# Expert block: residual and second bias seeded in the fc2 accumulation banks, with the gate division folded into the layer norm's epsilon

A Trainium2 kernel in raw Bass, reviewed for correctness before it was run.

## The reference

~~~python
import numpy as np
import jax
import jax.numpy as jnp
def _softmax(x, axis=-1):
    return jax.nn.softmax(x, axis=axis)
def _gelu(x):
    return jax.nn.gelu(x, approximate=True)
def _silu(x):
    return jax.nn.silu(x)
def _sigmoid(x):
    return jax.nn.sigmoid(x)
def _layernorm(x, axis=-1, eps=1e-05):
    m = jnp.mean(x, axis=axis, keepdims=True)
    v = jnp.var(x, axis=axis, keepdims=True)
    return (x - m) / jnp.sqrt(v + eps)
def _scatter_add(tgt, idx, src, axis=0):
    return tgt.at[idx].add(src)
def _segment_sum(src, seg, n):
    return jax.ops.segment_sum(src, seg, n)
kernel_name = 'mk_decoder_postln_d1_seqx_r4_defcd9'
def setup_inputs(seed: int=0):
    np.random.seed(seed)
    _w = jnp.asarray
    def _rec_inputs():
        import jax
        import jax.numpy as jnp
        _rk = jax.random.key(seed)
        x = -0.0002928 + 1 * jax.random.normal(jax.random.fold_in(_rk, 1), (16, 100, 256), jnp.float32)
        _lenS = 100 - jax.random.randint(jax.random.fold_in(_rk, 7), (16,), 0, max(1, 100 // 4) + 1, jnp.int32)
        _lenS2 = 361 - jax.random.randint(jax.random.fold_in(_rk, 8), (16,), 0, max(1, 361 // 4) + 1, jnp.int32)
        _ctx_1024P = jax.random.normal(jax.random.fold_in(_rk, 11), (16, 16, 256), jnp.float32)
        _ctx_1024c = jax.random.dirichlet(jax.random.fold_in(_rk, 511), 0.3 * jnp.ones((16,), jnp.float32), (16, 361))
        _ctx_1024t = jnp.einsum('bsk,bkd->bsd', _ctx_1024c, _ctx_1024P)
        _ctx_1024t = _ctx_1024t * jax.lax.rsqrt(jnp.mean(jnp.square(_ctx_1024t)) + 1e-12) * 0.953939
        ctx_1024 = -1.39393e-06 + 0.999914 * (_ctx_1024t + 0.3 * jax.random.normal(jax.random.fold_in(_rk, 611), (16, 361, 256), jnp.float32))
        return (x, ctx_1024, _lenS2)
    x, ctx_1024, _lenS2 = _rec_inputs()
    def _L0_attn_setup():
        import jax, jax.numpy as jnp
        import numpy as np
        D_MODEL = 256
        N_HEADS = 16
        HEAD_DIM = D_MODEL // N_HEADS
        SCALE = HEAD_DIM ** (-0.5)
        def apply_rotary(x):
            seq_len = x.shape[-2]
            freqs = 10000.0 ** (jnp.arange(0, HEAD_DIM, 2.0, dtype=jnp.float32) / HEAD_DIM)
            t = jnp.arange(seq_len, dtype=jnp.float32)
            angles = t[:, None] * freqs[None, :]
            sin = jnp.sin(angles)[None, None]
            cos = jnp.cos(angles)[None, None]
            x1, x2 = (x[..., ::2], x[..., 1::2])
            return jnp.concatenate([x1 * cos - x2 * sin, x2 * cos + x1 * sin], axis=-1)
        key = jax.random.key(seed)
        ks = jax.random.split(key, 5)
        B, T = (2, 512)
        std = D_MODEL ** (-0.5)
        return {'x': jax.random.normal(ks[0], (B, T, D_MODEL), dtype=jnp.float32), 'qkv_w': jax.random.normal(ks[1], (D_MODEL, 3 * D_MODEL), dtype=jnp.float32) * std, 'qkv_b': jnp.zeros((3 * D_MODEL,), dtype=jnp.float32), 'out_w': jax.random.normal(ks[2], (D_MODEL, D_MODEL), dtype=jnp.float32) * std, 'out_b': jnp.zeros((D_MODEL,), dtype=jnp.float32)}
    _L0_attn_all = _L0_attn_setup()
    _L0_attn_in = {k: v for k, v in _L0_attn_all.items() if k in ('qkv_w', 'qkv_b', 'out_w', 'out_b')}
    del _L0_attn_all
    def _L0_xattn_setup():
        import jax, jax.numpy as jnp
        import numpy as np
        import math
        B, S, DM, H, DK, DV = (2, 512, 256, 16, 64, 64)
        NEG = -1000000.0
        key = jax.random.key(seed)
        ks = jax.random.split(key, 12)
        inp = {'queries': jax.random.normal(ks[0], (B, S, DM), jnp.float32), 'keys': jax.random.normal(ks[1], (B, S, DM), jnp.float32), 'values': jax.random.normal(ks[2], (B, S, DM), jnp.float32), 'WQ': jax.random.normal(ks[3], (H, DM, DK), jnp.float32) / math.sqrt(DM), 'bQ': jax.random.normal(ks[4], (H, DK), jnp.float32) * 0.02, 'WK': jax.random.normal(ks[5], (H, DM, DK), jnp.float32) / math.sqrt(DM), 'bK': jax.random.normal(ks[6], (H, DK), jnp.float32) * 0.02, 'WV': jax.random.normal(ks[7], (H, DM, DV), jnp.float32) / math.sqrt(DM), 'bV': jax.random.normal(ks[8], (H, DV), jnp.float32) * 0.02, 'WO': jax.random.normal(ks[9], (H * DV, DM), jnp.float32) / math.sqrt(H * DV), 'bO': jax.random.normal(ks[10], (DM,), jnp.float32) * 0.02, 'source_seq_len': jax.random.randint(ks[11], (B,), 1, S + 1).astype(jnp.int64)}
        return inp
    _L0_xattn_all = _L0_xattn_setup()
    _L0_xattn_in = {k: v for k, v in _L0_xattn_all.items() if k in ('WQ', 'bQ', 'WK', 'bK', 'WV', 'bV', 'WO', 'bO')}
    del _L0_xattn_all
    def _L0_ffn_setup():
        import jax, jax.numpy as jnp
        import numpy as np
        B, S, D, E, F = (2, 512, 256, 14, 512)
        key = jax.random.key(seed)
        k = jax.random.split(key, 4)
        h = jax.random.normal(k[0], (B, S, D), dtype=jnp.float32)
        router_w = jax.random.normal(k[1], (D, E), dtype=jnp.float32) * 0.02
        w1 = jax.random.uniform(k[2], (E, D, F), dtype=jnp.float32, minval=-1.0, maxval=1.0) * float(np.sqrt(6.0 / D))
        w2 = jax.random.uniform(k[3], (E, F, D), dtype=jnp.float32, minval=-1.0, maxval=1.0) * float(np.sqrt(6.0 / F))
        b1 = jnp.zeros((E, F), dtype=jnp.float32)
        b2 = jnp.zeros((E, D), dtype=jnp.float32)
        return {'h': h, 'router_w': router_w, 'w1': w1, 'b1': b1, 'w2': w2, 'b2': b2}
    _L0_ffn_all = _L0_ffn_setup()
    _L0_ffn_in = {k: v for k, v in _L0_ffn_all.items() if k in ('router_w', 'w1', 'b1', 'w2', 'b2')}
    del _L0_ffn_all
    return {'x': x, 'ctx_1024': ctx_1024, '_lenS2': _lenS2, 'L0_attn_qkv_w': _L0_attn_in['qkv_w'], 'L0_attn_qkv_b': _L0_attn_in['qkv_b'], 'L0_attn_out_w': _L0_attn_in['out_w'], 'L0_attn_out_b': _L0_attn_in['out_b'], 'L0_xattn_WQ': _L0_xattn_in['WQ'], 'L0_xattn_bQ': _L0_xattn_in['bQ'], 'L0_xattn_WK': _L0_xattn_in['WK'], 'L0_xattn_bK': _L0_xattn_in['bK'], 'L0_xattn_WV': _L0_xattn_in['WV'], 'L0_xattn_bV': _L0_xattn_in['bV'], 'L0_xattn_WO': _L0_xattn_in['WO'], 'L0_xattn_bO': _L0_xattn_in['bO'], 'L0_ffn_router_w': _L0_ffn_in['router_w'], 'L0_ffn_w1': _L0_ffn_in['w1'], 'L0_ffn_b1': _L0_ffn_in['b1'], 'L0_ffn_w2': _L0_ffn_in['w2'], 'L0_ffn_b2': _L0_ffn_in['b2']}
def reference(x, ctx_1024, _lenS2, L0_attn_qkv_w, L0_attn_qkv_b, L0_attn_out_w, L0_attn_out_b, L0_xattn_WQ, L0_xattn_bQ, L0_xattn_WK, L0_xattn_bK, L0_xattn_WV, L0_xattn_bV, L0_xattn_WO, L0_xattn_bO, L0_ffn_router_w, L0_ffn_w1, L0_ffn_b1, L0_ffn_w2, L0_ffn_b2):
    import jax
    import jax.numpy as jnp
    def _L0_attn_ref(x, qkv_w, qkv_b, out_w, out_b):
        import jax, jax.numpy as jnp
        import numpy as np
        D_MODEL = 256
        N_HEADS = 16
        HEAD_DIM = D_MODEL // N_HEADS
        SCALE = HEAD_DIM ** (-0.5)
        def apply_rotary(x):
            seq_len = x.shape[-2]
            freqs = 10000.0 ** (jnp.arange(0, HEAD_DIM, 2.0, dtype=jnp.float32) / HEAD_DIM)
            t = jnp.arange(seq_len, dtype=jnp.float32)
            angles = t[:, None] * freqs[None, :]
            sin = jnp.sin(angles)[None, None]
            cos = jnp.cos(angles)[None, None]
            x1, x2 = (x[..., ::2], x[..., 1::2])
            return jnp.concatenate([x1 * cos - x2 * sin, x2 * cos + x1 * sin], axis=-1)
        B, T, D = x.shape
        qkv = x @ qkv_w + qkv_b
        q, k, v = jnp.split(qkv, 3, axis=-1)
        def to_heads(a):
            return a.reshape(B, T, N_HEADS, HEAD_DIM).transpose(0, 2, 1, 3)
        q, k, v = (to_heads(q), to_heads(k), to_heads(v))
        q = apply_rotary(q)
        k = apply_rotary(k)
        scores = jnp.einsum('bhqd,bhkd->bhqk', q, k) * SCALE
        weights = jax.nn.softmax(scores, axis=-1)
        attn = jnp.einsum('bhqk,bhkd->bhqd', weights, v)
        attn = attn.transpose(0, 2, 1, 3).reshape(B, T, D)
        return attn @ out_w + out_b
    def _L0_xattn_ref(queries, keys, values, WQ, bQ, WK, bK, WV, bV, WO, bO, source_seq_len):
        import jax, jax.numpy as jnp
        import numpy as np
        import math
        B, S, DM, H, DK, DV = (2, 512, 256, 16, 64, 64)
        NEG = -1000000.0
        Bq, Sq, _ = queries.shape
        Sk = keys.shape[1]
        Q = jnp.einsum('bsd,hdk->bhsk', queries, WQ) + bQ[None, :, None, :]
        K = jnp.einsum('btd,hdk->bhtk', keys, WK) + bK[None, :, None, :]
        V = jnp.einsum('btd,hdv->bhtv', values, WV) + bV[None, :, None, :]
        scores = jnp.einsum('bhsk,bhtk->bhst', Q, K) / math.sqrt(Q.shape[-1])
        causal_ok = jnp.arange(Sk)[None, :] <= jnp.arange(Sq)[:, None]
        pad_ok = jnp.arange(Sk)[None, :] < source_seq_len[:, None]
        allowed = causal_ok[None, None, :, :] & pad_ok[:, None, None, :]
        attn = jax.nn.softmax(jnp.where(allowed, scores, NEG), axis=-1)
        heads = jnp.einsum('bhst,bhtv->bhsv', attn, V)
        concat = heads.transpose(0, 2, 1, 3).reshape(Bq, Sq, -1)
        return concat @ WO + bO
    def _L0_ffn_ref(h, router_w, w1, b1, w2, b2):
        import jax, jax.numpy as jnp
        import numpy as np
        B, S, D, E, F = (2, 512, 256, 14, 512)
        Bb, Ss, Dd = h.shape
        x = h.reshape(-1, Dd)
        logits = x @ router_w
        assignments = jnp.argmax(logits, axis=-1)
        probs = jax.nn.softmax(logits, axis=-1)
        weights = jnp.take_along_axis(probs, assignments[:, None], axis=1)[:, 0]
        hid = jnp.einsum('nd,edf->nef', x, w1) + b1
        hid = jax.nn.gelu(hid, approximate=False)
        all_out = jnp.einsum('nef,efd->ned', hid, w2) + b2
        sel = jnp.take_along_axis(all_out, assignments[:, None, None], axis=1)[:, 0, :]
        moe_out = (sel * weights[:, None]).reshape(Bb, Ss, Dd)
        return moe_out
    x = _layernorm(x + _L0_attn_ref(x, L0_attn_qkv_w, L0_attn_qkv_b, L0_attn_out_w, L0_attn_out_b), axis=-1)
    x = _layernorm(x + _L0_xattn_ref(x, ctx_1024, ctx_1024, L0_xattn_WQ, L0_xattn_bQ, L0_xattn_WK, L0_xattn_bK, L0_xattn_WV, L0_xattn_bV, L0_xattn_WO, L0_xattn_bO, _lenS2), axis=-1)
    x = _layernorm(x + _L0_ffn_ref(x, L0_ffn_router_w, L0_ffn_w1, L0_ffn_b1, L0_ffn_w2, L0_ffn_b2), axis=-1)
    return x
_drawn_inputs = setup_inputs
def setup_inputs(seed=0):
    import zlib
    import numpy as np
    out = dict(_drawn_inputs(seed))
    spreads = {'L0_attn_qkv_b': (0.0, 0.1),
     'L0_attn_out_b': (0.0, 0.1),
     'L0_ffn_b1': (0.0, 0.669),
     'L0_ffn_b2': (0.0, 0.668)}
    factors = {'L0_xattn_bQ': 5.932, 'L0_xattn_bK': 8.0}
    for name, (base, spread) in spreads.items():
        noise = np.random.default_rng([zlib.crc32(name.encode()), seed]).standard_normal(out[name].shape)
        drawn = base * np.exp(spread * noise) if base else spread * noise
        out[name] = jnp.asarray(drawn.astype(out[name].dtype))
    for name, factor in factors.items():
        out[name] = (out[name] * factor).astype(out[name].dtype)
    return out
~~~

## The kernel before

This version passed the check below.

Parts that the change does not touch are left out, as marked.

~~~python
from contextlib import ExitStack
import numpy as np
import concourse.bass as bass
from concourse import mybir
F32 = mybir.dt.float32
F32R = mybir.dt.float32r
BF16 = mybir.dt.bfloat16
I32 = mybir.dt.int32
ALU = mybir.AluOpType
ACT = mybir.ActivationFunctionType
AX_X = mybir.AxisListType.X
B, T, D = 16, 100, 256
TK = 361
H = 16
HD = D // H
DK = 64
DC = H * DK
NE, F = 14, 512
P = 128
KC = D // P
GB = 2
NG = B // GB
GT = GB * T
UH = 4
UW = UH * T
UB = H // UH
PAIRS = DC // P
EB = 6
MORE = (B * T - 1) // P
ET = -(-(NE + MORE) // EB)
SLOTS = 4
XS = 4
YS = 4
NEG = -1.0e6
EPS = 1e-5
OUT_OF_RANGE = 4096
CAP = P * (MORE + 1)
ROW = D + 2
Y2S = 4
INSERTED = 2
LR = 4
INSERT_FROM = 10
FILL = 3
OB = 2
KB = 2
KM = 512 // (KB * T)
CTS = 1
TT = 125
NT = -(-B * T // TT)
RT = 4 * TT
QT = 2 * TT
NQ = -(-B * T // QT)
# ... lines 53 to 65 left out
STEPS = """
# ... lines 67 to 234 left out
PLAN = steps_of(STEPS)
PROJECTIONS = ("xT", "qk", "v", "qkT", "cT", "K", "out", "yT", "V", "Q", "wo", "rT", "logits", "rank", "vb", "wr_sum")
PIECES = {"qk": (0, 1), "v": (0, 1), "out": (2,), "K": (3, 4), "V": (5, 6), "wo": (9, 10), "vb": (9, 10)}
EITHER = ("qkT_out", "yT_out", "K_out", "Q_out", "rT_out", "V_out")
# ... lines 239 to 270 left out
def plain(step):
    return (step[0][:-2],) + step[1:] if step[0][:-2] in EITHER else step
def banks_in_turn(plan, count):
    bank_of, held_by, free = {}, {}, [(-1, p, None) for p in range(count)]
    held = {}
# ... lines 276 to 284 left out
def product(pair):
    return ("pv",) + ((pair[0], pair[1], 1) if pair[0] == "s" else tuple(pair[:3]))
def scored(step):
    _, side, b, c = step
    return [(side, b, 0), (side, b, 1)] if side == "s" else [(side, b, c)]
class Waits:
    def __init__(self, engine):
# ... lines 292 to 297 left out
def post_ln_decoder(nc, x, ctx, lens, qkv_w, qkv_b, out_w, out_b, WQ, bQ, WK, bK, WV, bV, WO, bO,
                    router_w, w1, b1, w2, b2, out):
    freqs = np.power(np.float32(10000.0), np.arange(0, HD, 2, dtype=np.float32) / np.float32(HD)).astype(np.float32)
    angles = (np.arange(T, dtype=np.float32)[:, None] * freqs[None, :]).astype(np.float32)
    cos, sin = np.cos(angles).astype(np.float32), np.sin(angles).astype(np.float32)
    turns = np.concatenate([cos, cos, -sin, sin], axis=1)
    rotary_table = np.concatenate([turns[(TT * j + np.arange(TT)) % T] for j in range(RT // TT)], axis=1)
    later = (np.arange(TT)[None, :] > np.arange(TT)[:, None]).astype(np.float32)
    later_twice = np.zeros((2, DK, 2, T), np.float32)
    later_twice[:, :, 0] = later[0:DK, 0:T]
    later_twice[:, 0:T - DK, 1] = later[DK:T, 0:T]
    own_head = HD ** -0.5 * (np.arange(P)[:, None] // HD % 2 == np.arange(2)[None, :]).astype(np.float32)
    def const(name, a):
        return nc.inline_tensor(np.ascontiguousarray(a, np.float32), name=name).ap()
    c_ident = const("c_ident", np.eye(P))
    c_rotary = const("c_rotary", rotary_table)
    c_later = const("c_later", later)
    c_later_twice = const("c_later_twice", later_twice.reshape(P, 2 * T))
    c_iota = const("c_iota", np.tile(np.arange(P), (P, 1)))
    c_own = const("c_own", own_head)
    c_less = const("c_less", np.tile(np.arange(NE) - P, (TT, 1)))
    c_experts_before = const("c_experts_before", np.tile(np.triu(np.ones((NE, NE)), 1).T.reshape(1, -1), (P, 1)))
    c_token = nc.inline_tensor(np.ascontiguousarray(np.arange(TT)[:, None] + TT * np.arange(NT)[None, :], np.int32), name="c_token").ap()
    empty_row = np.zeros((P, ROW), np.float32)
    empty_row[:, D + 1:] = np.full((P, 1), OUT_OF_RANGE, np.int32).view(np.float32)
    c_empty = const("c_empty", empty_row)
    c_filled = const("c_filled", np.tile(P * (1 + np.arange(MORE))[None, :], (P, 1)))
    ctx_mean = nc.dram_tensor("ctx_mean", [B, T, D], F32, kind="Internal").ap()
    rows = nc.dram_tensor("expert_rows", [(NE + 1) * CAP, ROW], F32, kind="Internal").ap()
    bank_of, bank_held_by = banks_in_turn(PLAN, 2)
    pairs = [pair for s in PLAN if s[0] == "scores" for pair in scored(s)]
    pair_place = {pair: k for k, pair in enumerate(pairs)}
    units = [pair + (u,) for pair in pairs for u in range(2)]
    unit_place = {unit: k for k, unit in enumerate(units)}
    top = ExitStack()
    with top:
        def sem(name):
            return top.enter_context(nc.semaphore(name))
        def psum(name, dt=F32):
            return top.enter_context(nc.psum_tensor(name, [P, 512], dt))
        def sb(name, shape, dt=F32, stack=top):
            return stack.enter_context(nc.sbuf_tensor(name, shape, dt))
        bank = [psum(f"bank{k}") for k in range(8)]
        ident = sb("ident", [P, P])
        iota = sb("iota", [P, P])
        xs = sb("xs", [P, XS, D])
        half_power = sb("half_power", [P, 1])
        logits_all = sb("logits_all", [TT, LR, NE])
        y2 = sb("y2", [TT, Y2S, ROW])
        token_id = sb("token_id", [TT, NT], I32)
        less = sb("less", [TT, NE])
# ... lines 349 to 352 left out
        logit_exp = sb("logit_exp", [TT, 2, NE])
        gate_sum = sb("gate_sum", [TT, NT])
        candidate = sb("candidate", [TT, 2, NE])
        first_top = sb("first_top", [TT, NT])
# ... lines 357 to 367 left out
        W_K = sb("W_K", [P, 2 * KC * DC], F32R, over_weights)
        W_V = sb("W_V", [P, 2 * KC * DC], F32R, over_weights)
        W_Q = sb("W_Q", [P, KC, DC], F32, over_weights)
        W_O = sb("W_O", [P, 2 * PAIRS * D], F32R, over_weights)
# ... lines 372 to 392 left out
        with att:
# ... lines 394 to 444 left out
            stats = ab("stats", [TT, 2, 6])
            waiter = ab("waiter", [1, 2])
            fixed_mark = ab("fixed_mark", [1, B])
            unfixed_mark = ab("unfixed_mark", [1, B])
# ... lines 449 to 518 left out
            def copy_of(unit):
                for kind, s in copied.items():
                    if (kind,) + unit in s.place:
                        return s.at((kind,) + unit)
            def values_there(b, c, t=None):
                k = 2 * (b % 2) + c
                parts = sum(len(tiles_of(n)) for n in range(b % 2, b, 2)) + (len(tiles_of(b)) if t is None else t - tiles_of(b)[0] + 1)
# ... lines 526 to 559 left out
            def ready_to_take(wait, kind, step):
# ... lines 561 to 568 left out
                elif kind == "rT":
                    wait(*projected.at(("logits", n - 1) if n else ("wr_sum", 0)))
                elif kind == "K":
                    if step[1] >= 2:
# ... lines 573 to 627 left out
            N_SMALL = 4 * 16
            N_KV = 16
            N_ROUTE = 10 * 16
            N_LATE = 5 * 16
            @block.sync
            def _(sp):
# ... lines 634 to 676 left out
                ):
                    sp.dma_start(dst, src, allow_slow_non_contiguous=True).then_inc(kv_in, 16)
                for k in (5, 6):
                    load_piece(k)
# ... lines 681 to 688 left out
                ):
                    sp.dma_start(dst, src, allow_slow_non_contiguous=True).then_inc(late_in, 16)
                for k in (7, 8):
                    load_piece(k)
# ... lines 693 to 698 left out
                for c, i, u in np.ndindex(2, 2, 2):
                    sp.dma_start(v_bias[i * DK:(i + 1) * DK, c * UH + 2 * u:c * UH + 2 * u + 2], bias_by_head[c, i, u],
                                 allow_slow_non_contiguous=True).then_inc(route_in, 16)
                sp.dma_start(Wr[:, :, :], router_w.rearrange("(c p) e -> p c e", p=P), allow_slow_non_contiguous=True).then_inc(route_late_in, 16)
                def do(step):
                    kind, n = step[0], step[-1]
# ... lines 705 to 727 left out
                under_Q = DC * KC // D
                sp.dma_start(b2r[:, 0:under_Q, :], b2.rearrange("(o e) d -> o e d", o=1)[:, 0:under_Q, :].broadcast_to([P, under_Q, D])).then_inc(b2_in, 16)
                wait(*projected.at(("wo", NT - 1)))
                sp.dma_start(b2r[:, under_Q:NE, :], b2.rearrange("(o e) d -> o e d", o=1)[:, under_Q:NE, :].broadcast_to([P, NE - under_Q, D])).then_inc(b2_in, 16)
            @block.gpsimd
            def _(pool):
                wait = Waits(pool)
                def check(b):
                    wait(lens_in, 16)
                    length = pool.value_load(len_row[0:1, b:b + 1])
                    with pool.If(length <= 0):
# ... lines 739 to 749 left out
                        pool.wait_ge(step, 5 * b + 3)
                        pool.partition_all_reduce(fix_a[:, :], fix_b[:, :], P, bass.bass_isa.ReduceOp.add).then_inc(step, 1)
                        pool.wait_ge(step, 5 * b + 4)
                        pool.tensor_scalar(fix_b[:, :], fix_a[:, :], 1.0 / TK, 0.0, ALU.mult, ALU.add).then_inc(step, 1)
                        pool.wait_ge(step, 5 * b + 5)
                        pool.dma_start(ctx_mean[b], fix_b[0:T, :]).then_inc(dma, 16)
# ... lines 756 to 766 left out
                def do(step):
# ... lines 768 to 784 left out
                    elif kind == "hot_p":
                        make_hot(pool, wait, n, biased, step)
                    elif kind == "keys_p":
                        wait(small_in, N_SMALL)
# ... lines 789 to 810 left out
                    elif kind == "scatter":
# ... lines 812 to 818 left out
                        pool.indirect_dma_start(out=rows, out_offset=bass.IndirectOffsetOnAxis(ap=place_i[0:size(n), n:n + 1], axis=0),
                                                in_=y2[0:size(n), n % Y2S, :], in_offset=None).then_inc(scattered[n % Y2S], 16)
                for step in PLAN:
                    do(step)
            @block.scalar
            def _(act):
# ... lines 825 to 830 left out
                def do(step):
# ... lines 832 to 894 left out
                    elif kind == "o_hi":
# ... lines 896 to 899 left out
                        if tile_under(b) >= 0:
                            wait(*projected.at(("out" if side == "s" else "wo", tile_under(b))))
                        for to, t in parts_in_ring(T * b, T, QT):
                            if side == "s":
# ... lines 904 to 918 left out
            def _(dve):
                wait = Waits(dve)
                took = taken_by["vector"]
                def do(step):
# ... lines 923 to 1035 left out
                    elif kind == "added":
                        side = step[1]
                        s, made = (0, "out") if side == "s" else (1, "wo")
                        wait(*projected.at((made, n)))
                        wait(*biased.at(("bias", side, n)))
                        residual = (xs[0:size(n), n % XS, :], y1[0:size(n), n % YS, :])[s]
                        took.mark(dve.tensor_tensor(residual, pj_bank[bank_of[made, n]][0:size(n), 0:D], residual, ALU.add), step)
                    elif kind == "stats":
# ... lines 1044 to 1050 left out
                        wait(*ln_stats.at(step))
                        dve.tensor_copy(waiter[0:1, s:s + 1], stats[0:1, s, 0:1])
                        ln_mean.mark(dve.bn_aggr(mean_var[0:w, s, :], stats[0:w, s, :]), step)
                        wait(*ln_mean.at(step))
# ... lines 1055 to 1075 left out
                    elif kind == "top":
                        tiles = pair_of_tiles(n)
                        w, two = slice(0, size(tiles[0])), slice(tiles[0], tiles[-1] + 1)
                        for t in tiles:
                            wait(*took.at(("logits_out", t)))
                        dve.tensor_reduce(top_logit[w, two], logits_all[w, tiles[0] % LR:tiles[-1] % LR + 1, :], AX_X, ALU.max).then_inc(top_ready, 1)
                    elif kind == "scale":
                        wait(top_ready, n + 1)
# ... lines 1084 to 1096 left out
                    elif kind == "choose":
                        tiles = pair_of_tiles(n)
                        k, w, two = len(tiles), slice(0, size(tiles[0])), slice(tiles[0], tiles[-1] + 1)
                        wait(route_in, N_ROUTE)
                        wait(top_ready, n + 1)
                        for j, t in enumerate(tiles):
                            i = dve.scalar_tensor_tensor(out=candidate[w, j, :], in0=logits_all[w, t % LR, :], scalar=top_logit[w, t:t + 1], in1=less[w, :],
                                                         op0=ALU.is_ge, op1=ALU.mult)
                        i.then_inc(candidate_ready, 1)
                        wait(candidate_ready, n + 1)
                        dve.tensor_reduce(first_top[w, two], candidate[w, 0:k, :], AX_X, ALU.min).then_inc(first_ready, 1)
                        wait(first_ready, n + 1)
                        if n:
                            wait(*projected.at(("rank", n - 1)))
                            wait(*took.at(("place", n - 1)))
                        if size(tiles[0]) < TT or k < 2:
                            dve.memset(chosen[:, :, :], 0.0).then_inc(first_ready, 1)
                            wait(first_ready, n + 2)
                        dve.tensor_scalar(first_row[w, two], first_top[w, two], float(P), float(CAP), ALU.add, ALU.mult)
                        i = dve.tensor_tensor(chosen[w, 0:k, :], candidate[w, 0:k, :], first_top[w, two].unsqueeze(2).broadcast_to([size(tiles[0]), k, NE]), ALU.is_equal)
                        chosen_ready.mark(i, step)
                    elif kind == "count":
                        at = 2 * (n % 2)
                        wait(route_set, 3)
                        wait(*chosen_ready.at(("choose", n)))
                        if n:
                            wait(*counted.at(("count", n - 1)))
                            wait(*projected.at(("rank", n - 1)))
                        dve.tensor_tensor(so_far[:, at + 1, :], so_far[:, at, :], chosen[:, 0, :], ALU.add).then_inc(count_step, 1)
                        wait(count_step, n + 1)
                        counted.mark(dve.tensor_tensor(so_far[:, (at + 2) % 4, :], so_far[:, at + 1, :], chosen[:, 1, :], ALU.add), step)
                    elif kind == "place":
                        tiles = pair_of_tiles(n)
                        k, w, two = len(tiles), slice(0, size(tiles[0])), slice(tiles[0], tiles[-1] + 1)
                        slot = tiles[0] % Y2S
                        wait(*gate_ready.at(("gate", n)))
                        for t in tiles:
                            wait(*id_ready.at(("id", t)))
                        dve.reciprocal(y2[w, slot:slot + k, D], gate_sum[w, two])
                        wait(*projected.at(("rank", n)))
                        for j, t in enumerate(tiles):
                            i = dve.scalar_tensor_tensor(out=place_part[w, j, :], in0=pj_bank[bank_of["rank", n]][w, j * NE:(j + 1) * NE],
                                                         scalar=first_row[w, t:t + 1], in1=chosen[w, j, :], op0=ALU.add, op1=ALU.mult)
                        i.then_inc(place_step, 1)
                        wait(place_step, 2 * n + 1)
                        dve.tensor_reduce(place_f[w, two], place_part[w, 0:k, :], AX_X, ALU.add).then_inc(place_step, 1)
                        wait(place_step, 2 * n + 2)
                        took.mark(dve.tensor_copy(place_i[w, two], place_f[w, two]), step)
                for step in PLAN:
                    do(step)
            @block.tensor
            def _(pe):
                wait = Waits(pe)
                def three(ps, lefts, rights):
                    pairs = [(0, 0), (0, 1), (1, 0)]
                    n = len(lefts[0])
                    for k in range(n):
                        for q, (a, b) in enumerate(pairs):
                            i = pe.matmul(ps, lefts[a][k], rights[b][k], start=(k == 0 and q == 0),
                                          stop=(k == n - 1 and q == 2))
                    return i
                def do(step):
# ... lines 1159 to 1236 left out
                    elif kind == "insert":
                        e = step[1]
                        wait(*exp_ready.at(("exp",) + pairs[-1] + (1,)))
                        for c in range(KC):
                            across, to = slice(c * P, (c + 1) * P), sc_bank[INSERTED * c + e][:, 0:P]
                            if n < INSERT_FROM // 2:
                                wait(early_in, INSERTED * 16)
                                i = pe.matmul(to, xs[:, 1 + e, across], ident[:, :], start=True, stop=False, skip_group_check=True)
                                continue
                            wait(*(biased.at(("hot_p", n)) if ("hot_p", n) in biased.place else taken_by["vector"].at(("hot_v", n))))
                            for t in pair_of_tiles(n):
                                wait(*ln_done.at(("ln", "x", t)))
# ... lines 1249 to 1273 left out
                    elif kind == "rank":
                        at = 2 * (n % 2)
                        wait(route_set, 3)
                        wait(*counted.at(("count", n)))
                        pe.matmul(ps[0:TT, 0:GB * NE], before_b[:, :], chosen[:, :, :].rearrange("p j e -> p (j e)"), start=True, stop=False)
                        i = pe.matmul(ps[0:TT, 0:GB * NE], ones_b[:, 0:TT], so_far[:, at:at + 2, :].rearrange("p j e -> p (j e)"), start=False, stop=True)
# ... lines 1280 to 1332 left out
                    elif kind == "pv":
# ... lines 1334 to 1340 left out
                        if p:
                            wait(*o_low.at(("o_lo",) + product(pairs[p - 1])[1:]))
                        wait(*(taken(("v", b)) if side == "s" else values_there(b, c)))
                        if side == "s":
                            for q in range(2):
# ... lines 1346 to 1352 left out
                        else:
                            for u in range(2):
                                for h in range(UH):
                                    head = 2 * (c * UH + h) + u
                                    r, col = DK * (h % 2), (2 * u + h // 2) * T
                                    i = pe.matmul(pv_bank[r:r + DK, col:col + T], vX[:, b % 2, head * DK:(head + 1) * DK],
                                                  probsT[:, k[c][u], h * T:(h + 1) * T], start=True, stop=True)
                        pv_done.mark(i, step)
                for step in PLAN:
                    do(step)
        experts_block(nc, top, sem, sb, bank, ident, iota, half_power, rows, ones_b, so_far[:, 2 * (-(-NT // 2) % 2), :], b1_rows, experts_before, filled_c,
                      held_w1, held_w2, b2r, scattered, w_in, b1_in, b2_in, tables_in, w1, w2, out)
def experts_block(nc, top, sem, sb, bank, ident, iota, half_power, rows, ones_b, chosen_sum, b1_rows, experts_before, filled_c,
                  held_w1, held_w2, b2r, scattered, w_in, b1_in, b2_in, tables_in, w1, w2, out):
    FT = F // P
    ALWAYS = NE + OB
    NBLK = NE + MORE
    LATER = range(ALWAYS, NBLK, OB)
    EARLY = 2
    EARLY_WEIGHTS = 6
    AHEAD = 4
    X_LOADS = ((2, 3), (0, 2), (3, 4), (4, 8), (8, NE))
    SLOTS_X = 3
    SLOTS_R = 4
    over = sb("over", [P, NE, MORE])
    n_more = sb("n_more", [P, NE])
    start_part = sb("start_part", [P, NE, NE])
    start = sb("start", [P, NE])
    stop = sb("stop", [P, NE])
    passed = sb("passed", [P, MORE, NE])
    passed_more = sb("passed_more", [P, MORE, NE])
    expert_f = sb("expert_f", [P, MORE])
    expert_i = sb("expert_i", [P, MORE], I32)
    nth_f = sb("nth_f", [P, MORE])
    home_f = sb("home_f", [P, MORE])
    home_i = sb("home_i", [P, MORE], I32)
    used_i = sb("used_i", [P, MORE], I32)
    b1c = sb("b1c", [P, NE, FT])
    w1s = held_w1 + [sb(f"w1_{k}", [P, KC, F]) for k in range(len(held_w1), NE)]
    w2s = held_w2 + [sb(f"w2_{k}", [P, FT, D]) for k in range(len(held_w2), NE)]
    xin = sb("xin", [P, NE, ROW])
    xTs = sb("xTs", [P, SLOTS_X, KC, P])
    hT = sb("hT", [P, SLOTS_X, FT, P])
    biased = sb("biased", [P, 2, D])
    summed = sb("summed", [P, 2, D])
    st = sb("st", [P, 2, 6])
    mv = sb("mv", [P, 2, 2])
    ve = sb("ve", [P, 2, 1])
    rs = sb("rs", [P, 2, 1])
    waiter = sb("waiter2", [1, 1])
    res = [sb(f"res{k}", [P, D]) for k in range(SLOTS_R)]
    warm = sb("warm", [1, 1])
    stored_mark = sb("stored_mark", [1, MORE])
    counts_ready = sem("counts_ready")
    more_step = sem("more_step")
    more_ready = sem("more_ready")
    b1_turned = sem("b1_turned")
    b1_ready = sem("b1_ready")
    w_more_in = [sem(f"w_more_in{k}") for k in range(AHEAD)]
    x_loaded = [sem(f"x_loaded{k}") for k in range(len(X_LOADS))]
    x_more_in = [sem(f"x_more_in{k}") for k in range(AHEAD)]
    out_stored = [sem(f"out_stored{k}") for k in range(SLOTS_R)]
    xT_ready = sem("xT_ready")
    xT_taken = sem("xT_taken")
    fc1_ready = sem("fc1_ready")
    gelu_ready = sem("gelu_ready")
    fc2_ready = sem("fc2_ready")
    y_free = sem("y_free")
    y_summed = sem("y_summed")
    st_ready = sem("st_ready")
    mv_ready = sem("mv_ready")
    ve_ready = sem("ve_ready")
    rs_ready = sem("rs_ready")
    res_ready = sem("res_ready")
    xT_bank, h_bank, y_bank = bank[0:2], bank[2:4], bank[4:6]
    count_bank, b1_bank = bank[6], bank[7]
    def x_of(n):
        if n < NE:
            return xin[:, n, :], x_loaded[[a <= n < b for a, b in X_LOADS].index(True)], 16
        return xin[:, n - NE, :], x_more_in[n % AHEAD], 16 * ((n - NE) // AHEAD + 1)
    def w_of(n):
        if n < NE:
            return (w1s[n], w_in[n], 32), (w2s[n], w_in[n], 32)
        there = w_more_in[n % AHEAD], 32 * ((n - NE) // AHEAD + 1)
        return (w1s[n - NE], *there), (w2s[n - NE], *there)
    def turned_after(n):
        return [k for k in ({0: (), 1: (2, 3)}.get(n, (n + EARLY,))) if k < ALWAYS]
    def in_use(engine, first):
        return engine.value_load(used_i[0:1, first - NE:first - NE + 1]) > 0
    block = top.enter_context(nc.Block(no_gpsimd_drain=True))
    @block.sync
    def _(sp):
        for k in range(Y2S):
# ... lines 1446 to 1453 left out
        def load_more(n):
            i = n - NE
            e = sp.value_load(expert_i[0:1, i:i + 1], min_val=0, max_val=NE - 1)
            at = sp.value_load(home_i[0:1, i:i + 1], min_val=0, max_val=(NE + 1) * (CAP // P) - 1)
            if i >= AHEAD:
                sp.wait_ge(*(x_of(n - AHEAD)[1:]))
                sp.wait_ge(*(w_of(n - AHEAD)[0][1:]))
            sp.wait_ge(res_ready, i + 1)
            sp.wait_ge(out_stored[i % SLOTS_R], 16 * (i // SLOTS_R + 1))
            sp.dma_start(xin[:, i, :], blocks_of_rows[bass.ds(at, 1)].rearrange("o r w -> r (o w)")).then_inc(x_more_in[n % AHEAD], 16)
            sp.wait_ge(fc2_ready, i + 1)
            sp.dma_start(w1s[i][:, :, :], w1[bass.ds(e, 1)].rearrange("o (c p) f -> p (o c) f", p=P)).then_inc(w_more_in[n % AHEAD], 16)
            sp.dma_start(w2s[i][:, :, :], w2[bass.ds(e, 1)].rearrange("o (c p) d -> p (o c) d", p=P)).then_inc(w_more_in[n % AHEAD], 16)
        for n in range(NE, ALWAYS):
            load_more(n)
# ... lines 1469 to 1473 left out
    def _(pe):
        pe.matmul(count_bank[:, 0:NE], ones_b[:, :], chosen_sum, start=True, stop=True).then_inc(counts_ready, 1)
        pe.wait_ge(b1_in, 16)
        pe.transpose(b1_bank[:, 0:NE * FT], b1_rows[:, :], ident[0:NE * FT, 0:NE * FT]).then_inc(b1_turned, 1)
        def turn_x(n):
            x, s, count = x_of(n)
            pe.wait_ge(s, count)
            for c in range(KC):
                i = pe.transpose(xT_bank[n % 2][:, c * P:(c + 1) * P], x[:, c * P:(c + 1) * P], ident[:, :])
            i.then_inc(xT_ready, 1)
        def fc1(n):
            w, s, count = w_of(n)[0]
            pe.wait_ge(s, count)
            pe.wait_ge(xT_taken, n + 1)
            for f in range(FT):
                for c in range(KC):
                    i = pe.matmul(h_bank[n % 2][:, f * P:(f + 1) * P], w[:, c, f * P:(f + 1) * P], xTs[:, n % SLOTS_X, c, :],
                                  start=(c == 0), stop=(c == KC - 1))
            i.then_inc(fc1_ready, 1)
        def fc2(n):
            w, s, count = w_of(n)[1]
            pe.wait_ge(s, count)
            pe.wait_ge(gelu_ready, n + 1)
            if n >= 2:
                pe.wait_ge(y_free, n - 1)
            for f in range(FT):
                i = pe.matmul(y_bank[n % 2][:, 0:D], hT[:, n % SLOTS_X, f, :], w[:, f, :], start=(f == 0), stop=(f == FT - 1))
            i.then_inc(fc2_ready, 1)
        for _ in range(FILL):
            pe.matmul(y_bank[1][:, 0:P], ident[:, :], ident[:, :], start=True, stop=True)
        def run(blocks, after):
            for n in blocks:
                fc1(n)
                for k in after(n):
                    turn_x(k)
                if n > blocks[0]:
                    fc2(n - 1)
            fc2(blocks[-1])
        run(list(range(ALWAYS)), turned_after)
        pe.wait_ge(more_ready, 3)
        for first in LATER:
            with pe.If(in_use(pe, first)):
                for n in range(first, first + OB):
                    turn_x(n)
                run(list(range(first, first + OB)), lambda n: ())
    @block.scalar
    def _(act):
        def take_x(n):
            if n < INSERTED:
                act.copy(xTs[:, n % SLOTS_X, 0, :], xT_bank[n][:, 0:P])
                act.copy(xTs[:, n % SLOTS_X, 1, :], h_bank[n][:, 0:P]).then_inc(xT_taken, 1)
                return
            act.wait_ge(xT_ready, n + 1 - INSERTED)
            act.copy(xTs[:, n % SLOTS_X, :, :].rearrange("p c t -> p (c t)"), xT_bank[n % 2][:, 0:D]).then_inc(xT_taken, 1)
        def gelu(n):
            if n < NE:
                bias = [b1c[:, n, f:f + 1] for f in range(FT)]
            else:
                e = act.value_load(expert_i[0:1, n - NE:n - NE + 1], min_val=0, max_val=NE - 1)
                bias = [b1c[:, bass.ds(e, 1), f:f + 1].rearrange("p o f -> p (o f)") for f in range(FT)]
            act.wait_ge(fc1_ready, n + 1)
            for f in range(FT):
                i = act.activation(hT[:, n % SLOTS_X, f, :], h_bank[n % 2][:, f * P:(f + 1) * P], ACT.Gelu, bias=bias[f])
            i.then_inc(gelu_ready, 1)
        def run(blocks, after):
            for n in blocks:
                if n == NE:
# ... lines 1541 to 1547 left out
        act.wait_ge(b1_turned, 1)
        act.copy(b1c[:, :, :].rearrange("p e c -> p (e c)"), b1_bank[:, 0:NE * FT]).then_inc(b1_ready, 1)
        act.wait_ge(b1_ready, 1)
        run(list(range(ALWAYS)), turned_after)
# ... lines 1552 to 1556 left out
        for k in range(SLOTS_R):
            act.wait_ge(out_stored[k], 16 * len(range(k, ALWAYS, SLOTS_R)))
        for first in LATER:
            with act.If(in_use(act, first)):
                for n in range(first, first + OB):
                    act.wait_ge(out_stored[n % SLOTS_R], 16 * (n // SLOTS_R + 1))
                act.copy(stored_mark[:, first - NE:first - NE + 1], ident[0:1, 0:1])
    @block.gpsimd
    def _(pool):
        flat = out.rearrange("b t d -> (b t) d")
        def run(blocks):
            for n in blocks:
                x, s, count = x_of(n)
                pool.wait_ge(ve_ready, n + 1)
                pool.tensor_tensor(rs[:, n % 2, :], ve[:, n % 2, :], half_power[:, :], ALU.pow).then_inc(rs_ready, 1)
                pool.wait_ge(s, count)
                pool.wait_ge(res_ready, n + 1)
                pool.indirect_dma_start(out=flat, out_offset=bass.IndirectOffsetOnAxis(ap=x[:, D + 1:ROW].bitcast(I32), axis=0),
                                        in_=res[n % SLOTS_R][:, :], in_offset=None, bounds_check=B * T - 1, oob_is_err=False).then_inc(out_stored[n % SLOTS_R], 16)
        run(list(range(ALWAYS)))
        pool.wait_ge(more_ready, 3)
# ... lines 1578 to 1581 left out
    def _(dve):
# ... lines 1583 to 1587 left out
        def wide(a, n, w):
            return a.unsqueeze(2).broadcast_to([n, a.shape[1], w])
        number = iota[:, 0:MORE]
        dve.wait_ge(tables_in, 32)
        dve.wait_ge(counts_ready, 1)
        link(dve.tensor_tensor(over[:, :, :], wide(count_bank[:, 0:NE], P, MORE), filled_c[:, :].unsqueeze(1).broadcast_to([P, NE, MORE]), ALU.is_gt))
        link(dve.tensor_reduce(n_more[:, :], over[:, :, :], AX_X, ALU.add))
        link(dve.tensor_tensor(start_part[:, :, :], n_more[:, :].unsqueeze(1).broadcast_to([P, NE, NE]), experts_before[:, :, :], ALU.mult))
        link(dve.tensor_reduce(start[:, :], start_part[:, :, :], AX_X, ALU.add))
        link(dve.tensor_tensor(stop[:, :], start[:, :], n_more[:, :], ALU.add))
        link(dve.tensor_tensor(passed[:, :, :], stop[:, :].unsqueeze(1).broadcast_to([P, MORE, NE]), wide(number, P, NE), ALU.is_le))
        dve.tensor_reduce(expert_f[:, :], passed[:, :, :], AX_X, ALU.add)
        link(dve.tensor_tensor(passed_more[:, :, :], passed[:, :, :], n_more[:, :].unsqueeze(1).broadcast_to([P, MORE, NE]), ALU.mult))
        link(dve.tensor_reduce(nth_f[:, :], passed_more[:, :, :], AX_X, ALU.add))
        link(dve.tensor_tensor(nth_f[:, :], number, nth_f[:, :], ALU.subtract))
        link(dve.scalar_tensor_tensor(out=home_f[:, :], in0=expert_f[:, :], scalar=float(CAP // P), in1=nth_f[:, :], op0=ALU.mult, op1=ALU.add))
        dve.tensor_scalar(home_i[:, :], home_f[:, :], 1.0, None, ALU.add).then_inc(more_ready, 1)
        dve.tensor_scalar(expert_i[:, :], expert_f[:, :], float(NE - 1), None, ALU.min).then_inc(more_ready, 1)
        dve.tensor_scalar(used_i[:, :], number, stop[:, NE - 1:NE], None, ALU.is_lt).then_inc(more_ready, 1)
        dve.wait_ge(more_ready, 3)
        dve.wait_ge(b2_in, 32)
        def run(blocks):
            for n in blocks:
                s = n % 2
                x, loaded, count = x_of(n)
                if n < NE:
                    b2 = b2r[:, n, :]
                else:
                    e = dve.value_load(expert_i[0:1, n - NE:n - NE + 1], min_val=0, max_val=NE - 1)
                    b2 = b2r[:, bass.ds(e, 1), :].rearrange("p o d -> p (o d)")
                dve.wait_ge(loaded, count)
                dve.wait_ge(fc2_ready, n + 1)
                dve.tensor_tensor(biased[:, s, :], y_bank[s][:, 0:D], b2, ALU.add).then_inc(y_free, 1)
                dve.wait_ge(y_free, n + 1)
                dve.scalar_tensor_tensor(out=summed[:, s, :], in0=biased[:, s, :], scalar=x[:, D:D + 1], in1=x[:, 0:D],
                                         op0=ALU.mult, op1=ALU.add).then_inc(y_summed, 1)
                dve.wait_ge(y_summed, n + 1)
                dve.bn_stats(st[:, s, :], summed[:, s, :]).then_inc(st_ready, 1)
                dve.wait_ge(st_ready, n + 1)
                dve.tensor_copy(waiter[0:1, 0:1], st[0:1, s, 0:1])
                dve.bn_aggr(mv[:, s, :], st[:, s, :]).then_inc(mv_ready, 1)
                dve.wait_ge(mv_ready, n + 1)
                dve.tensor_scalar(ve[:, s, :], mv[:, s, 1:2], EPS, None, ALU.add).then_inc(ve_ready, 1)
                dve.wait_ge(rs_ready, n + 1)
                if n >= SLOTS_R:
                    dve.wait_ge(out_stored[n % SLOTS_R], 16 * (n // SLOTS_R))
                dve.tensor_scalar(res[n % SLOTS_R][:, :], summed[:, s, :], mv[:, s, 0:1], rs[:, s, :], ALU.subtract, ALU.mult).then_inc(res_ready, 1)
        run(list(range(ALWAYS)))
        for first in LATER:
            with dve.If(in_use(dve, first)):
                run(list(range(first, first + OB)))
_INS = ["x", "ctx_1024", "_lenS2", "L0_attn_qkv_w", "L0_attn_qkv_b", "L0_attn_out_w", "L0_attn_out_b",
        "L0_xattn_WQ", "L0_xattn_bQ", "L0_xattn_WK", "L0_xattn_bK", "L0_xattn_WV", "L0_xattn_bV",
        "L0_xattn_WO", "L0_xattn_bO", "L0_ffn_router_w", "L0_ffn_w1", "L0_ffn_b1", "L0_ffn_w2", "L0_ffn_b2"]
_OUTS = [((B, T, D), "float32")]
def kernel(**inputs):
    import numpy as _np
    import concourse.bacc as _bacc
    from concourse import mybir as _mybir
    from concourse.bass_utils import run_bass_kernel_spmd as _run
    nc = _bacc.Bacc("TRN2", target_bir_lowering=False, num_devices=1)
    arrays, args = {}, []
    for name in _INS:
        a = _np.ascontiguousarray(inputs[name])
        arrays[f"in_{name}_dram"] = a
        args.append(nc.dram_tensor(f"in_{name}_dram", a.shape, _mybir.dt.from_np(a.dtype), kind="ExternalInput").ap())
    for i, (shape, dtype) in enumerate(_OUTS):
        dt = _mybir.dt.from_np(_np.dtype(dtype))
        args.append(nc.dram_tensor(f"out_{i}_dram", shape, dt, kind="ExternalOutput").ap())
# ... lines 1657 to 1661 left out
~~~

## The change

The change shortens the vector chain behind each expert block. The normalisation does not change when its input is scaled, so the rows carry the softmax denominator g instead of 1/g. The norm is then taken over g·x + b2 + fc2, with epsilon scaled by g². VectorE lays g·x + b2 into the PSUM bank before the second matmul, which adds onto it. Statistics and the final scale read PSUM directly, so the `biased` and `summed` passes are no longer needed.

~~~diff
--- before.py
+++ after.py
@@ -318,8 +318,9 @@
     c_less = const("c_less", np.tile(np.arange(NE) - P, (TT, 1)))
     c_experts_before = const("c_experts_before", np.tile(np.triu(np.ones((NE, NE)), 1).T.reshape(1, -1), (P, 1)))
     c_token = nc.inline_tensor(np.ascontiguousarray(np.arange(TT)[:, None] + TT * np.arange(NT)[None, :], np.int32), name="c_token").ap()
     empty_row = np.zeros((P, ROW), np.float32)
+    empty_row[:, D] = 1.0
     empty_row[:, D + 1:] = np.full((P, 1), OUT_OF_RANGE, np.int32).view(np.float32)
     c_empty = const("c_empty", empty_row)
     c_filled = const("c_filled", np.tile(P * (1 + np.arange(MORE))[None, :], (P, 1)))
     ctx_mean = nc.dram_tensor("ctx_mean", [B, T, D], F32, kind="Internal").ap()
@@ -1131,9 +1132,9 @@
                         slot = tiles[0] % Y2S
                         wait(*gate_ready.at(("gate", n)))
                         for t in tiles:
                             wait(*id_ready.at(("id", t)))
-                        dve.reciprocal(y2[w, slot:slot + k, D], gate_sum[w, two])
+                        dve.tensor_copy(y2[w, slot:slot + k, D], gate_sum[w, two])
                         wait(*projected.at(("rank", n)))
                         for j, t in enumerate(tiles):
                             i = dve.scalar_tensor_tensor(out=place_part[w, j, :], in0=pj_bank[bank_of["rank", n]][w, j * NE:(j + 1) * NE],
                                                          scalar=first_row[w, t:t + 1], in1=chosen[w, j, :], op0=ALU.add, op1=ALU.mult)
@@ -1392,10 +1393,9 @@
     w2s = held_w2 + [sb(f"w2_{k}", [P, FT, D]) for k in range(len(held_w2), NE)]
     xin = sb("xin", [P, NE, ROW])
     xTs = sb("xTs", [P, SLOTS_X, KC, P])
     hT = sb("hT", [P, SLOTS_X, FT, P])
-    biased = sb("biased", [P, 2, D])
-    summed = sb("summed", [P, 2, D])
+    eps_scaled = sb("eps_scaled", [P, 2, 1])
     st = sb("st", [P, 2, 6])
     mv = sb("mv", [P, 2, 2])
     ve = sb("ve", [P, 2, 1])
     rs = sb("rs", [P, 2, 1])
@@ -1416,12 +1416,12 @@
     xT_taken = sem("xT_taken")
     fc1_ready = sem("fc1_ready")
     gelu_ready = sem("gelu_ready")
     fc2_ready = sem("fc2_ready")
-    y_free = sem("y_free")
-    y_summed = sem("y_summed")
+    base_ready = sem("base_ready")
     st_ready = sem("st_ready")
     mv_ready = sem("mv_ready")
+    eps_ready = sem("eps_ready")
     ve_ready = sem("ve_ready")
     rs_ready = sem("rs_ready")
     res_ready = sem("res_ready")
     xT_bank, h_bank, y_bank = bank[0:2], bank[2:4], bank[4:6]
@@ -1493,12 +1493,11 @@
         def fc2(n):
             w, s, count = w_of(n)[1]
             pe.wait_ge(s, count)
             pe.wait_ge(gelu_ready, n + 1)
-            if n >= 2:
-                pe.wait_ge(y_free, n - 1)
+            pe.wait_ge(base_ready, n + 1)
             for f in range(FT):
-                i = pe.matmul(y_bank[n % 2][:, 0:D], hT[:, n % SLOTS_X, f, :], w[:, f, :], start=(f == 0), stop=(f == FT - 1))
+                i = pe.matmul(y_bank[n % 2][:, 0:D], hT[:, n % SLOTS_X, f, :], w[:, f, :], start=False, stop=(f == FT - 1), skip_group_check=True)
             i.then_inc(fc2_ready, 1)
         for _ in range(FILL):
             pe.matmul(y_bank[1][:, 0:P], ident[:, :], ident[:, :], start=True, stop=True)
         def run(blocks, after):
@@ -1605,34 +1604,47 @@
         dve.tensor_scalar(expert_i[:, :], expert_f[:, :], float(NE - 1), None, ALU.min).then_inc(more_ready, 1)
         dve.tensor_scalar(used_i[:, :], number, stop[:, NE - 1:NE], None, ALU.is_lt).then_inc(more_ready, 1)
         dve.wait_ge(more_ready, 3)
         dve.wait_ge(b2_in, 32)
+        def lay_base(n):
+            s = n % 2
+            x, loaded, count = x_of(n)
+            if n < NE:
+                b2 = b2r[:, n, :]
+            else:
+                e = dve.value_load(expert_i[0:1, n - NE:n - NE + 1], min_val=0, max_val=NE - 1)
+                b2 = b2r[:, bass.ds(e, 1), :].rearrange("p o d -> p (o d)")
+            dve.wait_ge(loaded, count)
+            if n >= 2:
+                dve.wait_ge(res_ready, n - 1)
+            dve.scalar_tensor_tensor(out=y_bank[s][:, 0:D], in0=x[:, 0:D], scalar=x[:, D:D + 1], in1=b2,
+                                     op0=ALU.mult, op1=ALU.add).then_inc(base_ready, 1)
+            if n >= 2:
+                dve.wait_ge(ve_ready, n - 1)
+            dve.scalar_tensor_tensor(out=eps_scaled[:, s, :], in0=x[:, D:D + 1], scalar=EPS, in1=x[:, D:D + 1],
+                                     op0=ALU.mult, op1=ALU.mult).then_inc(eps_ready, 1)
+        def norm(n, after):
+            s = n % 2
+            y = y_bank[s][:, 0:D]
+            dve.wait_ge(fc2_ready, n + 1)
+            dve.bn_stats(st[:, s, :], y).then_inc(st_ready, 1)
+            dve.wait_ge(st_ready, n + 1)
+            dve.tensor_copy(waiter[0:1, 0:1], st[0:1, s, 0:1])
+            dve.bn_aggr(mv[:, s, :], st[:, s, :]).then_inc(mv_ready, 1)
+            dve.wait_ge(mv_ready, n + 1)
+            dve.wait_ge(eps_ready, n + 1)
+            dve.tensor_tensor(ve[:, s, :], mv[:, s, 1:2], eps_scaled[:, s, :], ALU.add).then_inc(ve_ready, 1)
+            dve.wait_ge(rs_ready, n + 1)
+            if n >= SLOTS_R:
+                dve.wait_ge(out_stored[n % SLOTS_R], 16 * (n // SLOTS_R))
+            dve.tensor_scalar(res[n % SLOTS_R][:, :], y, mv[:, s, 0:1], rs[:, s, :], ALU.subtract, ALU.mult).then_inc(res_ready, 1)
+            for k in after:
+                lay_base(k)
         def run(blocks):
+            for n in blocks[:2]:
+                lay_base(n)
             for n in blocks:
-                s = n % 2
-                x, loaded, count = x_of(n)
-                if n < NE:
-                    b2 = b2r[:, n, :]
-                else:
-                    e = dve.value_load(expert_i[0:1, n - NE:n - NE + 1], min_val=0, max_val=NE - 1)
-                    b2 = b2r[:, bass.ds(e, 1), :].rearrange("p o d -> p (o d)")
-                dve.wait_ge(loaded, count)
-                dve.wait_ge(fc2_ready, n + 1)
-                dve.tensor_tensor(biased[:, s, :], y_bank[s][:, 0:D], b2, ALU.add).then_inc(y_free, 1)
-                dve.wait_ge(y_free, n + 1)
-                dve.scalar_tensor_tensor(out=summed[:, s, :], in0=biased[:, s, :], scalar=x[:, D:D + 1], in1=x[:, 0:D],
-                                         op0=ALU.mult, op1=ALU.add).then_inc(y_summed, 1)
-                dve.wait_ge(y_summed, n + 1)
-                dve.bn_stats(st[:, s, :], summed[:, s, :]).then_inc(st_ready, 1)
-                dve.wait_ge(st_ready, n + 1)
-                dve.tensor_copy(waiter[0:1, 0:1], st[0:1, s, 0:1])
-                dve.bn_aggr(mv[:, s, :], st[:, s, :]).then_inc(mv_ready, 1)
-                dve.wait_ge(mv_ready, n + 1)
-                dve.tensor_scalar(ve[:, s, :], mv[:, s, 1:2], EPS, None, ALU.add).then_inc(ve_ready, 1)
-                dve.wait_ge(rs_ready, n + 1)
-                if n >= SLOTS_R:
-                    dve.wait_ge(out_stored[n % SLOTS_R], 16 * (n // SLOTS_R))
-                dve.tensor_scalar(res[n % SLOTS_R][:, :], summed[:, s, :], mv[:, s, 0:1], rs[:, s, :], ALU.subtract, ALU.mult).then_inc(res_ready, 1)
+                norm(n, [k for k in (n + 2,) if k in blocks])
         run(list(range(ALWAYS)))
         for first in LATER:
             with dve.If(in_use(dve, first)):
                 run(list(range(first, first + OB)))
~~~

## The check

The check is the build for the chip, then a run in the instruction-level simulator with its race detector on. The run must end, and the outputs must be finite and agree with the reference within bounds. The ways it can end:

A. it passes
B. a data race: two accesses to the same memory (SBUF, PSUM or DRAM) that nothing orders, a PSUM bank conflict among them
C. a semaphore race: a wait that different increments can meet, or an increment or clear that is not ordered with a wait and can change what the wait sees
D. deadlock or hang: instructions wait on each other for ever, whether the build finds the cycle, the simulator stops, or the run times out
E. NaN or inf turns up in an output or on the way
F. wrong values: finite, but they differ from the reference by more than the check allows
G. a read of memory that was never written or still holds another tile's data, or an access out of bounds
H. the build refuses the kernel: no space, an operand or instruction that the hardware rules do not allow, or a check of the builder such as low-precision accumulation
I. the chip stops the program with an error

## The review, before the run

**Algebra.** With g = `gate_sum`, LN(x + (y+b2)/g) with eps equals LN(g·x + y + b2) with eps·g². `eps_scaled` computes x[D]·EPS·x[D], which is right. Empty rows get g = 1 and x = 0, so their variance stays harmless and their indices are out of range. Safe.

**PSUM reuse from block to block.** `lay_base(n)` waits `res_ready, n - 1`, so the last read of the bank by `norm(n-2)` is done. That norm had itself waited for fc2(n-2). `fc2(n)` waits `base_ready, n + 1`, and `norm(n)` waits `fc2_ready, n + 1`. Counts match over blocks 0..15 and the pairs in LATER. Safe.

**Small buffers.** `eps_scaled` is rewritten after `ve_ready, n - 1` and read after `eps_ready, n + 1`. `ve` and `rs` are ordered through Pool's waits on `ve_ready` and `res_ready` and VectorE's wait on `rs_ready`. Safe.

**Reloaded rows.** `load_more` overwrites `xin[:, i, :]` after `res_ready, i + 1`. That follows both reads in `lay_base(i)`, since `norm(i)` waits for fc2 and eps. Safe.

**Deadlock.** `lay_base(14)` runs after `norm(12)` and needs only an x load that waits on block 0. In LATER, the two leading `lay_base` calls need x loads that depend on much earlier blocks. No cycle is visible.

**Build.** The seed is an fp32 VectorE write to PSUM with both tensor inputs in SBUF. `skip_group_check` is already used by the insert matmuls. SBUF use falls.

**Least trusted place: the first use of `y_bank[1]`.** PE still issues, three times, `pe.matmul(y_bank[1][:, 0:P], ident[:, :], ident[:, :], start=True, stop=True)`, with no increment.

Before the change, VectorE touched this bank only after `fc2_ready`, so PE program order covered the fill. Now `lay_base(1)` writes `y_bank[1][:, 0:D]` from VectorE before any fc2.

The visible VectorE waits ahead of that write are:
- `tables_in` and `b2_in`, which count loads;
- `counts_ready`, raised by the count matmul, which precedes the fill in PE order;
- `more_ready` and the linked steps, which are VectorE's own;
- `x_loaded` for blocks 0 and 1, which are loads issued by SP.

The first PE increment after the fill is on `xT_ready` or `fc1_ready`, and `lay_base(1)` waits on neither. For n = 1 the `if n >= 2` wait is skipped as well. `base_ready` orders VectorE before fc2, not the fill before VectorE. Two engines therefore write columns 0..127 of bank 5 with nothing between them. This holds even if the fill normally finishes long before the rows arrive. The hidden SP lines would have to wait on later PE work to close it, and nothing suggests they do.

**Written bits, a second fault in the same place.** The Trainium skill's "PSUM — Partial Sum Buffer" says that VectorE writes do not change these bits. It also says that a starting matmul clears them over the whole bank in the quadrants it writes, then sets only its own columns.

After the fill, bank 5 has bits set for columns 0..127 and clear for 128..255. The first matmul of fc2(1), now `start=False`, adds in the first half and overwrites the seed in the second half. Expert 1's first 128 rows would lose g·x + b2 in half their features. Block 3 finds all 256 columns set.

Bank 4 depends on whatever last started a group there in the attention block. A narrow product would leave most of its columns clear, so block 0 is exposed too. If the race were not reported, the result would be finite and wrong.

The order of failure favours the race: the detector reports during the run, and the comparison comes after it.

Chances: A 4%, B 60%, C 2%, D 2%, E 1%, F 27%, G 2%, H 2%, I 0%.

Forecast: B

## The result

The version failed with a data race.

~~~text
PsumBankConflict: PSUM bank conflict (core 0): DVE WRITE(bank5) and the earlier PE WRITE(bank5) both use PSUM bank 5, partitions 0-31, and nothing orders them: the earlier instruction is PE instruction #2959 and engine DVE is only synchronized with PE instructions through #2955. Two engines may not access one 2048-byte PSUM bank within the same 32-partition quadrant at the same time, reads included and whether or not their bytes overlap (here partitions 0-127 on PE and 0-127 on DVE): the bank is one single-ported RAM per partition and the hardware does not arbitrate. On trn2 the NEFF runs to completion and NRT reports TRAINIUM_NC_ERROR_TYPE_PSUM_COLLISION (NRT_EXEC_COMPLETED_WITH_ERR, code 1004), a colliding read can return corrupted data and a colliding Activation or DVE write is mostly dropped; measured for every pairing of a PE write, an Activation read or write and a DVE read or write in one block, clean across quadrants and across banks. Order the two with a semaphore wait, or put them on different banks. (neuron-cc's scheduler fences such pairs, in a pass concourse does not run; Tile serializes the accesses to each PSUM bank.)
Prior Instruction I-8376 :  PE Matmult out=[dt.float32@bank5_set:[[512, 128], [1, 128]]] in=[dt.float32@ident_set:[[128, 128], [1, 128]], dt.float32@ident_set:[[128, 128], [1, 128]]] start_tensor_calc=True stop_tensor_calc=True tile_size=(128, 128) tile_position=(0, 0) 
Current Instruction I-9832 : DVE TensorScalarPtr wait:S[x_loaded1]>=16 out=[dt.float32@bank5_set:[[512, 128], [1, 256]]] in=[dt.float32@xin_set+258:[[3612, 128], [1, 256]], dt.float32@xin_set+514:[[3612, 128], [1, 1]], dt.float32@b2r_set+256:[[3584, 128], [1, 256]]] op0=AluOpType.mult reverse0=False op1=AluOpType.add reverse1=False apply_transpose=False is_tensor_scalar_addr=False is_scalar_tensor_tensor=True is_tensor_tensor_scan=False negate_second_output=False  update:S[base_ready]++1
~~~

## The repair

A later version passed the same check. Against the failing version:

~~~diff
--- before.py
+++ after.py
@@ -1412,18 +1412,19 @@
     x_loaded = [sem(f"x_loaded{k}") for k in range(len(X_LOADS))]
     x_more_in = [sem(f"x_more_in{k}") for k in range(AHEAD)]
     out_stored = [sem(f"out_stored{k}") for k in range(SLOTS_R)]
     xT_ready = sem("xT_ready")
     xT_taken = sem("xT_taken")
     fc1_ready = sem("fc1_ready")
     gelu_ready = sem("gelu_ready")
     fc2_ready = sem("fc2_ready")
     base_ready = sem("base_ready")
+    filled = sem("filled")
     st_ready = sem("st_ready")
     mv_ready = sem("mv_ready")
     eps_ready = sem("eps_ready")
     ve_ready = sem("ve_ready")
     rs_ready = sem("rs_ready")
     res_ready = sem("res_ready")
     xT_bank, h_bank, y_bank = bank[0:2], bank[2:4], bank[4:6]
     count_bank, b1_bank = bank[6], bank[7]
     def x_of(n):
@@ -1492,20 +1493,22 @@
             i.then_inc(fc1_ready, 1)
         def fc2(n):
             w, s, count = w_of(n)[1]
             pe.wait_ge(s, count)
             pe.wait_ge(gelu_ready, n + 1)
             pe.wait_ge(base_ready, n + 1)
             for f in range(FT):
                 i = pe.matmul(y_bank[n % 2][:, 0:D], hT[:, n % SLOTS_X, f, :], w[:, f, :], start=False, stop=(f == FT - 1), skip_group_check=True)
             i.then_inc(fc2_ready, 1)
-        for _ in range(FILL):
-            pe.matmul(y_bank[1][:, 0:P], ident[:, :], ident[:, :], start=True, stop=True)
+        for s in range(2):
+            for c in range(KC):
+                i = pe.matmul(y_bank[s][:, c * P:(c + 1) * P], ones_b[:, :], ones_b[:, :], start=(c == 0), stop=(c == KC - 1), skip_group_check=True)
+        i.then_inc(filled, 1)
         def run(blocks, after):
             for n in blocks:
                 fc1(n)
                 for k in after(n):
                     turn_x(k)
                 if n > blocks[0]:
                     fc2(n - 1)
             fc2(blocks[-1])
         run(list(range(ALWAYS)), turned_after)
@@ -1608,18 +1611,20 @@
         def lay_base(n):
             s = n % 2
             x, loaded, count = x_of(n)
             if n < NE:
                 b2 = b2r[:, n, :]
             else:
                 e = dve.value_load(expert_i[0:1, n - NE:n - NE + 1], min_val=0, max_val=NE - 1)
                 b2 = b2r[:, bass.ds(e, 1), :].rearrange("p o d -> p (o d)")
             dve.wait_ge(loaded, count)
+            if n == 0:
+                dve.wait_ge(filled, 1)
             if n >= 2:
                 dve.wait_ge(res_ready, n - 1)
             dve.scalar_tensor_tensor(out=y_bank[s][:, 0:D], in0=x[:, 0:D], scalar=x[:, D:D + 1], in1=b2,
                                      op0=ALU.mult, op1=ALU.add).then_inc(base_ready, 1)
             if n >= 2:
                 dve.wait_ge(ve_ready, n - 1)
             dve.scalar_tensor_tensor(out=eps_scaled[:, s, :], in0=x[:, D:D + 1], scalar=EPS, in1=x[:, D:D + 1],
                                      op0=ALU.mult, op1=ALU.mult).then_inc(eps_ready, 1)
         def norm(n, after):
~~~

## Which parts matter

Each of these was run through the same check:

- only the part of the repair at lines 1421 to 1421 (from `st_ready = sem("st_ready")`) of the failing version: failed with a data race, as before
- the repair without its part at lines 1501 to 1502 (from `for _ in range(FILL):`) of the failing version: deadlocked ("DeadlockException: Deadlock detected! / simulate(): machine quiescent with 41 timeline(s) still parked — deadlock: /   core 0 I-7959: parked on SemWait { wait: SyncWait { sync_type: semaphore, id: 252, ant_name: Some("res_ready"), wait_mode: sem_ge_imm, wait_value: Some(1), wait_reg: None }, receive_overhead_ns: 0 }")
- the repair without its part at lines 1617 to 1617 (from `if n >= 2:`) of the failing version: failed with a data race, as before

## Why

**Fault.** The change lets VectorE write, before any fc2, a bank that PE still fills at the start of the block:

`pe.matmul(y_bank[1][:, 0:P], ident[:, :], ident[:, :], start=True, stop=True)`

These FILL matmuls increment nothing. Before the change, VectorE first touched `y_bank` after `dve.wait_ge(fc2_ready, n + 1)`. Fc2 follows the fill in PE order, so that wait covered the fill. Now `run` opens with `for n in blocks[:2]: lay_base(n)`, and `lay_base` writes `y_bank[s][:, 0:D]` before any fc2.

**Events.** `bank[4:6]` makes `y_bank[1]` bank 5. The prior instruction in the message is a PE matmul of `ident` by `ident` into 128 columns of bank 5, which is a fill. The current one reads `xin_set+258`. ROW is 258, so that is block 1. Its other input, `b2r_set+256`, is 1·D, and its scalar `xin_set+514` is 258 + D. It is therefore `lay_base(1)`, which waits on `x_loaded1`, the load of blocks 0 and 1. For n = 1 the `if n >= 2` waits are skipped.

In this block, VectorE's one visible wait on PE ahead of that write is `counts_ready`, raised by the count matmul, which stands before the fill. The tool puts VectorE's knowledge at #2955 and the fill at #2959. That fits count matmul, transpose and three fills at one instruction each, though this numbering is inferred.

**Repair.** PE now increments `filled` after its last fill, and `lay_base(0)` waits for it before its write. VectorE's program order then covers `lay_base(1)`. This is real ordering and not a silenced check.

The runs show that both ends are needed:
- Declaring the semaphore alone still races.
- Without the wait it still races.
- Without the fill part, the increment is gone while the wait stays, and the run deadlocks. In VectorE's code `lay_base(0)` stands before `norm(0)`. VectorE stops at `filled`, so the first `res_ready` increment, later in `norm(0)`, never comes. The parked `res_ready` >= 1 fits SP's `sp.wait_ge(res_ready, i + 1)` at i = 0, because Pool would stop earlier, at `ve_ready`. The message does not name the engine.

**The other half of the fill part.** The new fill also covers all 256 columns of both banks, with `start` only at c == 0. By the PSUM rules this leaves the written bits of those columns set. The old fill cleared bank 5's bits and set only columns 0..127, so fc2(1), with `start=False`, would overwrite the seed in columns 128..255. This answers a second fault, in the values.

**Not settled.** No run isolates the second fault, because one part holds both the increment and the new fill shape. The old fill with the increment and the wait was not run. The bits of bank 4 before the repair depend on code left out above. The change from `ident` to `ones_b` as operand does not affect the values, since VectorE overwrites those columns.

## On a chip

Yes, if the two accesses overlap in time: the Trainium skill's "PSUM — Partial Sum Buffer" says a collision in one bank and quadrant ends the run with status 1004, and that a colliding VectorE write is mostly dropped. A fill that landed after the seed would also overwrite its first 128 columns, by the code. Nothing shown says how often the timing on a chip would bring the two together. Without any overlap, the clear written bits of bank 5 would, by the same page's rules, still lose block 1's seed in columns 128..255.

## The review in hindsight

The review was right in both letter and place. The deciding step was to list every visible wait on VectorE before `lay_base(1)` and ask which PE instruction raises each one. It found that `counts_ready` "precedes the fill in PE order" and that "the first PE increment after the fill is on `xT_ready` or `fc1_ready`", on which `lay_base(1)` does not wait. The tool message says the same with its two instruction numbers.

It also noticed that the old `fc2_ready` wait had covered the fill without saying so, and that the change moved the first touch ahead of it. Its second finding, the clear written bits in columns 128..255, agrees with the shape of the repaired fill, but no run tested it alone. The places it called safe, among them the `res_ready`, `base_ready` and `eps_ready` counts and the absence of a cycle, are left unchanged in the version that passed. No real flaw stands out.

## What to carry to other kernels

When a change lets an engine touch a buffer earlier than it used to, look again at every older access that was covered by a wait which now comes later, warm-up work included. An instruction that increments nothing has no completion signal of its own, so check that the new writer waits on an increment raised after that instruction has completed; the increment of a trailing nop does not show that. When VectorE seeds a PSUM bank for matmuls without a start flag, also work out which columns have their written bits set, because the Trainium skill's "PSUM — Partial Sum Buffer" says VectorE writes do not set them.
